# A change to a kernel

A Trainium2 kernel in raw Bass. Each change is traced through the code before it is run; then its result is given, and at the end why.

## The inputs

From the reference program:

~~~python
kernel_name = 'mk_flamingo_gated_d2_seqx_r8_8a2b3d'
~~~

The reference program's inputs, by name, type and shape:

~~~text
x: float32 [16, 64, 256]
ctx_1024: float32 [16, 64, 128]
mask_BxS2_bf1: bool [16, 64]
g_xattn: float32 [2]
g_ffn: float32 [2]
L0_xattn_Wq: float32 [256, 256]
L0_xattn_bq: float32 [256]
L0_xattn_Wk: float32 [128, 256]
L0_xattn_bk: float32 [256]
L0_xattn_Wv: float32 [128, 256]
L0_xattn_bv: float32 [256]
L0_xattn_Wkv_dca: float32 [128, 512]
L0_xattn_bkv_dca: float32 [512]
L0_xattn_qn_w: float32 [16]
L0_xattn_qn_b: float32 [16]
L0_xattn_kn_w: float32 [16]
L0_xattn_kn_b: float32 [16]
L0_xattn_kn_dca_w: float32 [16]
L0_xattn_kn_dca_b: float32 [16]
L0_xattn_Wo: float32 [256, 256]
L0_xattn_bo: float32 [256]
L0_ffn_gate_w: float32 [16, 256]
L0_ffn_Wg: float32 [16, 256, 64]
L0_ffn_Wu: float32 [16, 256, 64]
L0_ffn_Wd: float32 [16, 64, 256]
L0_ffn_sWg: float32 [256, 64]
L0_ffn_sWu: float32 [256, 64]
L0_ffn_sWd: float32 [64, 256]
L0_ffn_shared_gate_w: float32 [256, 1]
L1_xattn_Wq: float32 [256, 2048]
L1_xattn_Wk: float32 [128, 1024]
L1_xattn_Wv: float32 [128, 1024]
L1_xattn_Wo: float32 [2048, 256]
L1_ffn_lut: float32 [16]
L1_ffn_gate_idx: int32 [688, 256]
L1_ffn_up_idx: int32 [688, 256]
L1_ffn_down_idx: int32 [256, 688]
~~~

## The kernel

This version passes the check below. Parts that the changes do not touch are left out, as marked.

~~~python
from contextlib import ExitStack
import numpy as np
import concourse.bass as bass
from concourse import mybir
ALU = mybir.AluOpType
ACT = mybir.ActivationFunctionType
F32 = mybir.dt.float32
F32R = mybir.dt.float32r
BF16 = mybir.dt.bfloat16
I32 = mybir.dt.int32
U32 = mybir.dt.uint32
U8 = mybir.dt.uint8
AX = mybir.AxisListType.X
P = 128
B, S, D = 16, 64, 256
DV = 128
GROUPS = 4
TG = B * S // GROUPS
BG = TG // S
# ... lines 20 to 23 left out
MAIN = S - DCA
PARTS = ((0, MAIN), (MAIN, S))
# ... lines 26 to 59 left out
    def up(self):
        self.n += 1
        return self.sem, 1
    def at(self, g, n):
        return self.sem, g * self.per_group + (n + self.base)
    def last(self, g):
        return self.sem, self.n + self.base
def build(nc, a):
    ctx = ExitStack()
    with ctx:
# ... lines 70 to 75 left out
        ps = ctx.enter_context(nc.psum_tensor("ps", [P, 8, 512], F32))[:]
        x = sb("x", [P, GROUPS * TILES, D])
        ctx_T = sb("ctx_T", [P, B * S])
# ... lines 79 to 87 left out
        mask_row8 = sb("mask_row8", [1, B * S], U8)
# ... lines 89 to 123 left out
        def bc_last(v, n):
            return v.unsqueeze(2).broadcast_to([v.shape[0], v.shape[1], n])
# ... lines 126 to 146 left out
        sgu_lo, sd_lo, wr_lo = wS(wS_lo)
        def wF(w):
            n = DC * FC * P
            return (w[:, 0:n].rearrange("p (c n) -> p c n", c=DC), w[:, n:2 * n].rearrange("p (c n) -> p c n", c=DC),
                    w[:, 2 * n:2 * n + FC * D].rearrange("p (c n) -> p c n", c=FC))
        fg_hi, fu_hi, fd_hi = wF(wB_hi)
        fg_lo, fu_lo, fd_lo = wF(wB_lo)
        waited = sem("waited")
        const_in, gates_in, x0_in, x_in, ctxT_in, vec_in, lut_in, mask_in = (
            sem(n) for n in ("const_in", "gates_in", "x0_in", "x_in", "ctxT_in", "vec_in", "lut_in", "mask_in"))
        wA1_in, wA2_in, wS_in, sel_in, setup_pool, setup_act, setup_dve, out_done = (
            sem(n) for n in ("wA1_in", "wA2_in", "wS_in", "sel_in", "setup_pool", "setup_act", "setup_dve", "out_done"))
        ident_ready, mask_cleared = sem("ident_ready"), sem("mask_cleared")
        front = signals("front", stat=4, var_ready=1, rstd_ready=1, xn_ready=2, xT_done=1, hi_ready=1, lo_ready=1)
        A = signals("A", dve=5, act=1, ctx_hi=2, ctx_lo=2, kv_done=2, q_done=1, v_ready=2, offset_ready=TILES,
                    squared=2, grp_var=1, grp_guess=1, scaled=2, qT_done=2, kT_ready=2,
                    qx_ready=2, scores_done=1, maxed=4, shifted=2, exp_ready=2, summed=4, recip_ready=2,
                    probs_ready=4, pT_done=2, pT_ready=2, pv_done=1, an_hi=1, an_lo=1,
                    o_done=1, x_done=1, prep_hi=1, prep_lo=2)
        centred, wA_hi_ready, wA_lo_ready = sem("centred"), sem("wA_hi_ready"), sem("wA_lo_ready")
        A_prep_in = sem("A_prep_in")
        ident_A_ready, tg_ready = sem("ident_A_ready"), sem("tg_ready")
        bias_hi_ready, bias_lo_ready = sem("bias_hi_ready"), sem("bias_lo_ready")
        ctxT0_in, x1_in, cols_in = sem("ctxT0_in"), sem("x1_in"), sem("cols_in")
        padded, sel_ready, vec2_in = sem("padded"), sem("sel_ready"), sem("vec2_in")
        wv_hi_ready, wv_lo_ready = sem("wv_hi_ready"), sem("wv_lo_ready")
        CH = EC + 1
        Bp = signals("B", dve=12, logits_done=1, shifted=1, exp_ready=1, gate_ready=1, comb_ready=2,
                     combT_done=1, combT_hi=1, combT_lo=1, gu_done=CH, tanh_ready=CH, h1=CH, h2=CH, bc_done=CH,
                     h3=CH, h_hi=CH, h_lo=CH, out_done=1, x_done=TILES, join_done=4, join_hi=4, join_lo=4)
        B_prep_in = sem("B_prep_in")
# ... lines 178 to 184 stand in the diff
        Dp = signals("D", gu_done=FC, tanh_ready=FC, h1=FC, h3=FC, h_hi=FC, h_lo=FC, out_done=TILES,
                     x_done=TILES)
        free_at_start = [s.start_at(n) for s, n in ((A["x_done"], 1), (Bp["x_done"], 1), (C["x_done"], 1),
                                                    (Dp["x_done"], 1), (Bp["join_lo"], 1), (Bp["h2"], 3), (Dp["h3"], 3))]
        def front_stats(dve, f, g):
            for t in range(TILES):
                nc.vector.bn_stats(stats[:, t, :], x[:, g * TILES + t, :]).then_inc(*front["stat"].up())
            for t in range(TILES):
                dve.wait_ge(*front["stat"].at(f, t + 1))
                dve.sem_inc(waited, 1)
                nc.vector.bn_aggr(mv[:, t, :], stats[:, t, :]).then_inc(*front["stat"].up())
            dve.wait_ge(*front["stat"].at(f, 4))
            nc.vector.tensor_scalar(ve, mv[:, :, 1], 1e-5, None, ALU.add).then_inc(*front["var_ready"].up())
        def front_norm(dve, f, g):
            dve.wait_ge(*front["rstd_ready"].at(f, 1))
            for t in range(TILES):
                nc.vector.tensor_scalar(xn[:, t, :], x[:, g * TILES + t, :], mv[:, t, 0:1], rstd[:, t:t + 1],
                                        ALU.subtract, ALU.mult).then_inc(*front["xn_ready"].up())
        def front_dve(dve, f, g):
            front_stats(dve, f, g)
            front_norm(dve, f, g)
        def front_pool(pool, f):
            pool.wait_ge(*front["var_ready"].at(f, 1))
            nc.gpsimd.tensor_tensor(rstd, ve, expo, ALU.pow).then_inc(*front["rstd_ready"].up())
        def front_pool_offset(pool, f):
            front_pool(pool, f)
            pool.wait_ge(*front["rstd_ready"].at(f, 1))
            pool.sem_inc(waited, 1)
            for t in range(TILES):
                nc.gpsimd.tensor_scalar(offset[:, t:t + 1], mv[:, t, 0:1], rstd[:, t:t + 1], -1.0, ALU.mult,
                                        ALU.mult).then_inc(*A["offset_ready"].up())
# ... lines 216 to 251 left out
        probs = take(TILES * 1024).rearrange("p (t k n) -> p t k n", t=TILES, n=S)
# ... lines 253 to 260 left out
        kT = take(DC * BG * S).rearrange("p (k n) -> p k n", n=S)
        qx = take(2 * DC * TG).rearrange("p (k h n) -> p k h n", h=2, n=S)
# ... lines 263 to 317 left out
        def pe_A_scores(pe, n):
            pe.wait_ge(*A["kT_ready"].at(n, 2))
            pe.wait_ge(*A["qx_ready"].at(n, 2))
            for c in range(DC):
                for b in range(BG):
                    k = c * BG + b
                    for p in range(PAIRS0):
                        r = slice(32 * p, 32 * p + 32)
                        last = nc.tensor.matmul(ps[:, p, k * S:(k + 1) * S], qx[r, k].rearrange("p h n -> p (h n)"),
                                                kT[r, k], start=k == 0, stop=False, skip_group_check=True)
            last.then_inc(*A["scores_done"].up())
        def pe_A_shift(pe, g, t):
            pe.wait_ge(*A["maxed"].at(g, 2 * t + 2))
            for c in range(2):
                o = ps[:, 2 * t + c, :].rearrange("p (k n) -> p k n", n=S)
                for i, (lo, hi) in enumerate(PARTS):
                    first = 16 * i + 8 * c
                    last = nc.tensor.matmul(o[:, :, lo:hi], ident_A, bc_last(neg_maxA[:, t, first:first + 8], hi - lo),
                                            start=False, stop=True, skip_group_check=True)
            last.then_inc(*A["shifted"].up())
# ... lines 338 to 357 left out
        def act_A_qk(act, n):
            act.wait_ge(*A["qT_done"].at(n, 1))
            for h in range(2):
                nc.scalar.activation(qx[:, :, h, :], ps[:, QT, :].rearrange("p (k n) -> p k n", n=S), ACT.Identity,
# ... lines 362 to 369 left out
        def dve_A_var(dve, n, order):
# ... lines 371 to 376 left out
            nc.vector.tensor_scalar(gvar, gssq, 1.0 / HD0, 1e-6, ALU.mult, ALU.add).then_inc(*A["grp_var"].up())
        def dve_A_scale(dve, n):
            dve.wait_ge(*A["grp_guess"].at(n, 1))
            nc.vector.tensor_tensor(gsq, guess, guess, ALU.mult).then_inc(*A["dve"].up())
            dve.wait_ge(*A["dve"].at(n, 3))
            nc.vector.scalar_tensor_tensor(out=gfix, in0=gsq, scalar=-0.5, in1=gvar, op0=ALU.mult,
                                           op1=ALU.mult).then_inc(*A["dve"].up())
            dve.wait_ge(*A["dve"].at(n, 4))
            nc.vector.scalar_tensor_tensor(out=grs, in0=gfix, scalar=1.5, in1=guess, op0=ALU.add,
                                           op1=ALU.mult).then_inc(*A["dve"].up())
            dve.wait_ge(*A["dve"].at(n, 5))
            r = grs.rearrange("p (t k h) -> p t k h", t=TILES, k=2)
            for k, v in enumerate((ps[:, Q_BANK, :].rearrange("p (t n) -> p t n", t=TILES), ps[:, KV:KV + 2, 0:D])):
                if k:
                    dve.wait_ge(*A["v_ready"].at(n, 2))
                nc.vector.tensor_tensor(qk4[:, :, k, :].rearrange("p t (h n) -> p t h n", n=HD0),
                                        v.rearrange("p t (h n) -> p t h n", n=HD0),
                                        r[:, :, k, :].unsqueeze(3).broadcast_to([P, TILES, H0, HD0]),
                                        ALU.mult).then_inc(*A["scaled"].up())
        def dve_A_k(dve, n):
            dve.wait_ge(*A["qT_done"].at(n, 2))
            for i, (lo, hi) in enumerate(PARTS):
                nc.vector.tensor_scalar(kT[:, :, lo:hi], ps[:, KT, :].rearrange("p (k n) -> p k n", n=S)[:, :, lo:hi],
                                        cols[:, 2 + 2 * i:3 + 2 * i], cols[:, 3 + 2 * i:4 + 2 * i],
                                        ALU.mult, ALU.add).then_inc(*A["kT_ready"].up())
        def pe_A_probs(pe, g, t):
            pe.wait_ge(*A["probs_ready"].at(g, 2 * t + 2))
# ... lines 404 to 407 left out
        def pe_A_values(pe, g, part):
# ... lines 409 to 412 left out
            for i in part:
                for h in range(2):
                    for p in range(PAIRS0):
                        for b in range(2):
                            r = slice(S * b, S * b + S)
                            last = nc.tensor.matmul(ps[32 * p:32 * p + 32, values_bank(g, b), i * S:(i + 1) * S],
                                                    v2[g % 2][r, i % TILES, i // TILES * PAIRS0 + p, h],
                                                    pT[r, p // 2, p % 2 * 4 + i, h * S:(h + 1) * S],
# ... lines 421 to 428 left out
        def act_A_exp(act, g, t):
            act.wait_ge(*A["shifted"].at(g, t + 1))
            nc.scalar.activation(split_tokens(probs[:, t]), split_tokens(ps[:, 2 * t:2 * t + 2, :]), ACT.Exp,
                                 scale=HD0 ** -0.5).then_inc(*A["exp_ready"].up())
# ... lines 433 to 440 left out
        def attended(g):
            first, last = values_bank(g, 0), values_bank(g, 1)
            return ps[:, first:last + 1:last - first, 0:DC * P].rearrange("p b (i n) -> p b i n", n=S)
        def by_batch(v):
            return split_tokens(v).rearrange("p (i b n) -> p b i n", b=2, n=S)
# ... lines 446 to 455 left out
        def dve_A_top(dve, g, t):
            dve.wait_ge(*A["scores_done"].at(g, 1))
            s = split_tokens(ps[:, 2 * t:2 * t + 2, :]).rearrange("p (k n) -> p k n", n=S)
            for i, (lo, hi) in enumerate(PARTS):
                nc.vector.tensor_reduce(neg_maxA[:, t, 16 * i:16 * i + 16], s[:, :, lo:hi], AX,
                                        ALU.max, negate=True).then_inc(*A["maxed"].up())
        def dve_A_sum(dve, g, t):
            dve.wait_ge(*A["exp_ready"].at(g, t + 1))
            for i, (lo, hi) in enumerate(PARTS):
                nc.vector.tensor_reduce(smA[:, t, 16 * i:16 * i + 16], probs[:, t, :, lo:hi], AX,
                                        ALU.add).then_inc(*A["summed"].up())
            dve.wait_ge(*A["summed"].at(g, 2 * t + 2))
            nc.vector.reciprocal(rcA[:, t, :], smA[:, t, :]).then_inc(*A["recip_ready"].up())
# ... lines 469 to 474 left out
        def dve_A_add(dve, g):
            dve.wait_ge(*A["o_done"].at(g, 1))
            xg = x[:, g * TILES:(g + 1) * TILES, :]
            nc.vector.scalar_tensor_tensor(out=xg, in0=ps[:, out_bank(g), :].rearrange("p (t n) -> p t n", t=TILES),
                                           scalar=tg[:, 0:1], in1=xg, op0=ALU.mult,
                                           op1=ALU.add).then_inc(*A["x_done"].up())
        def pool_A_scale(pool, g, t):
            pool.wait_ge(*A["recip_ready"].at(g, t + 1))
            for i, (lo, hi) in enumerate(PARTS):
                v = probs[:, t, :, lo:hi]
                nc.gpsimd.tensor_tensor(v, v, bc_last(rcA[:, t, 16 * i:16 * i + 16], hi - lo),
                                        ALU.mult).then_inc(*A["probs_ready"].up())
# ... lines 487 to 581 left out
        def act_A_start(act):
            for half in range(2):
                r = slice(half * S, half * S + S)
# ... lines 585 to 631 left out
        def dve_A_start(dve):
            def centre(v, first, n):
# ... lines 634 to 636 left out
                nc.vector.tensor_scalar(mean, mean, 1.0 / HD0, None, ALU.mult).then_inc(centred, 1)
                dve.wait_ge(centred, first + 2)
                nc.vector.tensor_tensor(h, h, bc_last(mean, HD0), ALU.subtract).then_inc(centred, 1)
# ... lines 640 to 660 left out
            nc.vector.tensor_tensor(bias_r[S:P, 0:3 * D], bias[S:P, 0:3 * D], bias_r[S:P, 0:3 * D].bitcast(F32),
                                    ALU.subtract).then_inc(bias_lo_ready, 1)
            dve.wait_ge(bias_hi_ready, 2)
            nc.vector.tensor_tensor(bias_r[S:P, b_out], bias[S:P, b_out], bias_r[S:P, b_out].bitcast(F32),
# ... lines 665 to 667 left out
            nc.vector.tensor_scalar(q_scale, parity, cols[:, 0:1], None, ALU.mult).then_inc(setup_dve, 1)
            nc.vector.tensor_scalar(q_shift, parity, cols[:, 1:2], None, ALU.mult).then_inc(setup_dve, 1)
# ... lines 670 to 749 left out
        eq = take(TILES * E * TOPK).rearrange("p (t n k) -> p t n k", t=TILES, k=TOPK)
        wsum, wrec, whalf, sgate = (take(TILES) for _ in range(4))
        th, h1, h2, h3 = ([take(TG) for _ in range(3)] for _ in range(4))
        take_r = carver(workr)
        h_hi, h_lo = ([take_r(TG) for _ in range(3)] for _ in range(2))
        comb_rows = take_r(TG)
        combT_hi, combT_lo = comb_rows[0:E + 1], comb_rows[LOWER:LOWER + E + 1]
        sel = take_r((EC + 1) * P).rearrange("p (k n) -> p k n", k=EC + 1)
        JOIN = ((wM_hi, wM_lo), (wM_hi, wM_lo), (wN_hi, wN_lo), (wN_hi, wN_lo))
        def rows_B(k):
            return P if k < EC else F
        def gate_of(k):
            return ps[:, (3, 4, 1)[k % 3], 0:TG]
        def up_of(k):
            return ps[:, (3, 4, 1)[k % 3], TG:2 * TG]
        def spread_of(k):
            return ps[:, (5, 2)[k % 2], 0:TG]
        def gate_B(g, k):
            bank = (6, 5, 4, 1, 0, 3, 1, 4, 3)[k] if g == 0 else (3, 4, 1)[k % 3]
            return ps[:, bank, 0:TG]
        def up_B(g, k):
            bank = (6, 5, 4, 1, 0, 3, 1, 4, 3)[k] if g == 0 else (3, 4, 1)[k % 3]
            return ps[:, bank, TG:2 * TG] if k < EC else ps[F:2 * F, bank, 0:TG]
        def logits_B(g):
            return ps[:, 2 if g else 4, 0:TILES * NL]
        def combT_B(g):
            return ps[0:E + 1, 6, TG:2 * TG]
        def pe_B_logits(pe, g):
            x_split(pe, 4 + g)
            for t in range(TILES):
                for c in range(DC):
                    last = mm3(logits_B(g)[:, t * NL:(t + 1) * NL], xT_hi[:, c, t * P:(t + 1) * P],
# ... lines 782 to 788 stand in the diff
                    for c in range(DC):
                        last = mm3(o, w_hi[:, k // 2, c, col],
                                   w_lo[:, k // 2, c, col], xT_hi[:, c, :], xT_lo[:, c, :], c == 0, c == DC - 1)
            else:
                for c in range(DC):
                    last = mm3(gate_B(g, k), sgu_hi[:, c, :], sgu_lo[:, c, :], xT_hi[:, c, :],
                               xT_lo[:, c, :], c == 0, c == DC - 1)
            last.then_inc(*Bp["gu_done"].up())
        def pe_B_comb(pe, g):
            pe.wait_ge(*Bp["x_done"].at(g, 0))
            pe.wait_ge(*Bp["comb_ready"].at(g, 2))
            for t in range(TILES):
                last = nc.tensor.transpose(combT_B(g)[:, t * P:(t + 1) * P], comb[:, t, :], ident)
            last.then_inc(*Bp["combT_done"].up())
        def pe_B_spread(pe, g, k):
            if k == 0:
                pe.wait_ge(*Bp["combT_hi"].at(g, 1))
                pe.wait_ge(*Bp["combT_lo"].at(g, 1))
            if k >= 2:
                pe.wait_ge(*Bp["h3"].at(g, k - 1))
            o = spread_of(k)
            nc.tensor.matmul(o, sel[:, k, :], comb_rows, start=True, stop=True).then_inc(*Bp["bc_done"].up())
        def pe_B_down(pe, g, k):
            pe.wait_ge(*Bp["h_hi"].at(g, k + 1))
            pe.wait_ge(*Bp["h_lo"].at(g, k + 1))
            d_hi, d_lo = (ed_hi[:, k // 2, k % 2, :], ed_lo[:, k // 2, k % 2, :]) if k < EC else (sd_hi, sd_lo)
            for t in range(TILES):
                last = mm3(ps[:, 6 + t, 0:D], h_hi[k % 3][:, t * P:(t + 1) * P],
                           h_lo[k % 3][:, t * P:(t + 1) * P], d_hi, d_lo, k == 0, k == EC)
            if k == EC:
                last.then_inc(*Bp["out_done"].up())
        def pe_B_join(pe, g, r):
            if r == 0:
                pe.wait_ge(B_prep_in, g * 16)
            pe.wait_ge(*Bp["join_lo"].at(g, r))
            join_products(stage, 0, r)
        def pe_AB(pe):
            a, g = GROUPS - 1, 0
            pe.wait_ge(setup_dve, 6)
            pe.wait_ge(setup_act, 1)
            pe_A_values(pe, a - 1, range(2, 4))
            pe.wait_ge(*A["prep_lo"].at(0, 2))
            x_split(pe, 4 + g)
            pe_B_gate_up(pe, g, 0)
            pe_B_logits(pe, g)
            pe_A_shift(pe, a, 0)
            pe_A_shift(pe, a, 1)
            pe.wait_ge(*A["an_lo"].at(a - 1, 1))
            pe_A_out(pe, a - 1)
# ... lines 838 to 849 stand in the diff
            pe.wait_ge(sel_ready, 2)
            pe.wait_ge(*Bp["h2"].at(g, 3))
            pe_B_spread(pe, g, 0)
            pe.wait_ge(*A["an_lo"].at(a, 1))
            pe_B_spread(pe, g, 1)
            pe_A_out(pe, a)
            pe.wait_ge(*A["x_done"].at(a, 0))
            pe_B_down(pe, g, 0)
            pe_B_spread(pe, g, 2)
            pe.wait_ge(*A["x_done"].at(GROUPS, 0))
            for k in range(5, EC):
                if k == 6:
                    pe.wait_ge(*A["prep_lo"].at(3, 2))
                pe_B_gate_up(pe, g, k)
                pe_B_spread(pe, g, k - 2)
                pe_B_down(pe, g, k - 4)
            pe_B_gate_up(pe, g, EC)
            pe.wait_ge(*Bp["h2"].at(g, 5))
            front_pe(pe, 5, 0)
            for k in range(EC - 4, EC - 1):
                pe_B_spread(pe, g, k + 2)
                pe_B_down(pe, g, k)
            pe_B_down(pe, g, EC - 1)
            pe_B_down(pe, g, EC)
        def pe_B(pe, g):
# ... lines 875 to 882 stand in the diff
            pe_B_spread(pe, g, 1)
            pe_B_join(pe, g, 1)
            pe_B_gate_up(pe, g, 4)
            pe_B_down(pe, g, 0)
            pe_B_spread(pe, g, 2)
            pe_B_down(pe, g, 1)
            pe_B_spread(pe, g, 3)
            for k in range(5, EC + 1):
                pe_B_gate_up(pe, g, k)
                if k == 5:
                    pe_B_join(pe, g, 2)
                if k == EC:
                    pe.wait_ge(*Bp["join_lo"].at(g, 3))
                    front_pe(pe, 5 + g, 0)
                pe_B_down(pe, g, k - 3)
                pe_B_spread(pe, g, k - 1)
            pe_B_down(pe, g, EC - 2)
            pe_B_spread(pe, g, EC)
            pe.wait_ge(*front["lo_ready"].at(5 + g, 1))
            pe_B_join(pe, g, 3)
            pe_B_down(pe, g, EC - 1)
# ... lines 904 to 909 stand in the diff
        def act_B_router(act, g):
            act.wait_ge(*Bp["shifted"].at(g, 1))
            nc.scalar.activation(ex, ex, ACT.Exp).then_inc(*Bp["exp_ready"].up())
            nc.scalar.activation(sgate, lgs[:, :, E], ACT.Tanh, scale=0.5).then_inc(*Bp["gate_ready"].up())
        def act_B_comb(act, g):
            act.wait_ge(*Bp["combT_done"].at(g, 1))
            nc.scalar.copy(combT_hi, combT_B(g)).then_inc(*Bp["combT_hi"].up())
        def act_B_upper(act, g, k):
            act.wait_ge(*Bp["h3"].at(g, k + 1))
            n = rows_B(k)
            nc.scalar.copy(h_hi[k % 3][0:n], h3[k % 3][0:n]).then_inc(*Bp["h_hi"].up())
        def join_of(g, r):
            return (ps[:, 0, :] if g else joined[:, r]).rearrange("p (h n) -> p h n", h=2)
        def act_B_join(act, g, r):
            if g:
                act.wait_ge(*Bp["join_done"].at(g, r + 1))
            elif r == 0:
                act.wait_ge(*A["x_done"].at(GROUPS, 0))
                act.wait_ge(joined_dve, 2)
            w = JOIN[r][0][:, bass.ds(g * HG + 2 * (r % 2), 2), :]
            nc.scalar.copy(w, join_of(g, r)).then_inc(*Bp["join_hi"].up())
        def act_AB(act):
            a, g = GROUPS - 1, 0
            nc.scalar.preload_act_table_set("exp_and_others")
            act_B_tanh(act, g, 0)
            act_A_exp(act, a, 0)
# ... lines 936 to 943 stand in the diff
            act_B_comb(act, g)
            act_B_upper(act, g, 0)
            act_B_tanh(act, g, 4)
            act_B_upper(act, g, 1)
            for k in range(5, EC):
                act_B_tanh(act, g, k)
                act_B_upper(act, g, k - 3)
                act_B_join(act, g, k - 5)
            act_B_tanh(act, g, EC)
            act_B_upper(act, g, EC - 3)
            front_upper(act, 5, 0)
            for k in range(EC - 2, EC + 1):
                act_B_upper(act, g, k)
            act_B_join(act, g, 3)
        def act_B(act, g):
# ... lines 959 to 966 stand in the diff
                act_B_tanh(act, g, k)
                act_B_upper(act, g, k - 2)
                if k in (3, 5):
                    act_B_join(act, g, k // 2)
            front_upper(act, 5 + g, 0)
            act_B_upper(act, g, EC - 1)
            act_B_upper(act, g, EC)
            act_B_join(act, g, 3)
        def dve_B_gated(dve, g, k):
            n = rows_B(k)
            dve.wait_ge(*Bp["tanh_ready"].at(g, k + 1))
            nc.vector.scalar_tensor_tensor(out=h1[k % 3][0:n], in0=th[k % 3][0:n], scalar=1.0,
                                           in1=gate_B(g, k)[0:n], op0=ALU.add,
                                           op1=ALU.mult).then_inc(*Bp["h1"].up())
            dve.wait_ge(*Bp["h1"].at(g, k + 1))
            nc.vector.tensor_tensor(h2[k % 3][0:n], h1[k % 3][0:n], up_B(g, k), ALU.mult).then_inc(*Bp["h2"].up())
        def dve_B_weighted(dve, g, k):
            n = rows_B(k)
            dve.wait_ge(*Bp["h2"].at(g, k + 1))
            dve.wait_ge(*Bp["bc_done"].at(g, k + 1))
            nc.vector.tensor_tensor(h3[k % 3][0:n], h2[k % 3][0:n], spread_of(k)[0:n],
                                    ALU.mult).then_inc(*Bp["h3"].up())
        def dve_B_join(dve, g, r):
            dve.wait_ge(*Bp["join_hi"].at(g, r + 1))
            hi, lo = (w[:, bass.ds(g * HG + 2 * (r % 2), 2), :] for w in JOIN[r])
            nc.vector.tensor_tensor(lo, join_of(g, r),
                                    hi.bitcast(F32), ALU.subtract).then_inc(*Bp["join_lo"].up())
        def dve_B_logits(dve, g):
            dve.wait_ge(*Bp["logits_done"].at(g, 1))
            nc.vector.tensor_copy(lgs, logits_B(g).rearrange("p (t n) -> p t n", t=TILES)
                                  ).then_inc(*Bp["dve"].up())
        def dve_B_choice(dve, g):
# ... lines 999 to 1003 left out
            nc.vector.tensor_tensor(ex, lgs[:, :, 0:E], m8[:, :, 0:1].broadcast_to([P, TILES, E]),
                                    ALU.subtract).then_inc(*Bp["shifted"].up())
# ... lines 1006 to 1015 left out
        def dve_B_weights(dve, g):
            dve.wait_ge(*Bp["dve"].last(g))
            dve.wait_ge(*Bp["exp_ready"].at(g, 1))
            nc.vector.tensor_tensor(wsel, ex, chosen, ALU.mult).then_inc(*Bp["dve"].up())
# ... lines 1020 to 1024 left out
            nc.vector.tensor_scalar(whalf, wrec, 0.5, None, ALU.mult).then_inc(*Bp["dve"].up())
            dve.wait_ge(*Bp["dve"].last(g))
            nc.vector.tensor_tensor(comb[:, :, 0:E], wsel, bc_last(whalf, E), ALU.mult).then_inc(*Bp["comb_ready"].up())
            dve.wait_ge(*Bp["gate_ready"].at(g, 1))
            nc.vector.tensor_scalar(comb[:, :, E], sgate, 0.25, 0.25, ALU.mult, ALU.add).then_inc(*Bp["comb_ready"].up())
# ... lines 1030 to 1033 left out
        def dve_B_add(dve, g):
            dve.wait_ge(*Bp["out_done"].at(g, 1))
            for t in range(TILES):
                xt = x[:, g * TILES + t, :]
                nc.vector.scalar_tensor_tensor(out=xt, in0=ps[:, 6 + t, 0:D], scalar=tg[:, 1:2], in1=xt,
                                               op0=ALU.mult, op1=ALU.add).then_inc(*Bp["x_done"].up())
            dve.wait_ge(*Bp["x_done"].at(g, TILES))
        def dve_AB(dve):
# ... lines 1042 to 1048 left out
            dve_B_choice(dve, g)
            dve_A_add(dve, a - 1)
            dve_B_weights(dve, g)
            dve_B_gated(dve, g, 0)
            dve_B_gated(dve, g, 1)
            dve_B_gated(dve, g, 2)
            front_stats(dve, 5, 1)
            dve_A_lower(dve, a)
            dve_B_comb(dve, g)
            dve_B_weighted(dve, g, 0)
            dve_B_gated(dve, g, 3)
            dve_B_weighted(dve, g, 1)
            dve_B_gated(dve, g, 4)
            dve_A_add(dve, a)
            front_norm(dve, 5, 1)
            for k in range(5, EC):
                dve_B_weighted(dve, g, k - 3)
                dve_B_gated(dve, g, k)
                dve_B_join(dve, g, k - 5)
            dve_B_weighted(dve, g, EC - 3)
            dve_B_gated(dve, g, EC)
            dve_B_weighted(dve, g, EC - 2)
            front_lower(dve, 5, 0)
            dve_B_weighted(dve, g, EC - 1)
            dve_B_weighted(dve, g, EC)
            dve_B_join(dve, g, 3)
            dve_B_add(dve, g)
        def dve_B(dve, g):
            front_stats(dve, 5 + g, after(g))
            dve_B_logits(dve, g)
            dve_B_choice(dve, g)
# ... lines 1080 to 1088 stand in the diff
                dve_B_weighted(dve, g, k - 2)
                dve_B_gated(dve, g, k)
                if k in (3, 5):
                    dve_B_join(dve, g, k // 2)
            dve_B_weighted(dve, g, EC - 1)
            front_lower(dve, 5 + g, 0)
            dve_B_weighted(dve, g, EC)
            dve_B_join(dve, g, 3)
            dve_B_add(dve, g)
        def pool_B(pool, g):
            front_pool(pool, 5 + g)
            for k in range(EC + 1):
                n = rows_B(k)
                pool.wait_ge(*Bp["h_hi"].at(g, k + 1))
                nc.gpsimd.tensor_tensor(h_lo[k % 3][0:n], h3[k % 3][0:n], h_hi[k % 3][0:n].bitcast(F32),
                                        ALU.subtract).then_inc(*Bp["h_lo"].up())
        def sp_B(sp, g):
            sp.dma_start(stage, a["wC"][bass.ds(g, 1)].rearrange("o p n -> p (o n)")).then_inc(B_prep_in, 16)
            sp.wait_ge(B_prep_in, g * 16)
            sp.sem_inc(waited, 1)
            sp.wait_ge(*Bp["join_done"].at(g, 4))
            sp.sem_inc(waited, 1)
        take = carver(work)
        qt = take(PAIRS1 * 2 * TG).rearrange("p (j b h n) -> p j b h n", j=PAIRS1, b=BG, h=2)
        pC = take(2 * 512).rearrange("p (s k n) -> p s k n", s=2, k=8)
        smC, rcC = (take(4 * 8).rearrange("p (s n) -> p s n", s=4) for _ in range(2))
        bits = take(4 * RMAX).bitcast(I32).rearrange("p (b n) -> p b n", b=4)
        lev = take(8 * RMAX).rearrange("p (j n) -> p j n", j=8)
        take_r = carver(workr)
        pT_hi, pT_lo = (take_r(TILES * 512).rearrange("p (t n) -> p t n", t=TILES) for _ in range(2))
        cx_hi, cx_lo = (take_r(TILES * DV).rearrange("p (t n) -> p t n", t=TILES) for _ in range(2))
# ... lines 1120 to 1142 left out
                for c in range(DC):
                    last = mm3(q_of(n)[:, h * TG:(h + 1) * TG], wM_hi[:, hh, c * DV:(c + 1) * DV],
                               wM_lo[:, hh, c * DV:(c + 1) * DV], xT_hi[:, c, :], xT_lo[:, c, :],
                               c == 0, c == DC - 1)
            last.then_inc(*C["q_done"].up())
        def pe_C_start(pe):
            x_split(pe, 8)
            pe_C_query(pe, 0, 0)
            pe.wait_ge(*Bp["x_done"].at(GROUPS, 0))
            for n in range(1, PAIRS1):
                pe_C_query(pe, 0, n)
        def pe_C(pe, g, more):
            def scores(u, s):
                if u == 0 and s == 0:
                    pe.wait_ge(*C["mask_ready"].at(g, 2))
                if u:
                    pe.wait_ge(*C["exp_ready"].at(g, s + 1))
                nc.tensor.matmul(ps[:, 3 + s, :], ones_row, mask_rows.rearrange("p a n -> p (a n)"),
                                 start=True, stop=False)
                pe.wait_ge(*C["q_ready"].at(g, u * PAIRS1 + 2 * s + 2))
                for jj in range(2):
                    for b in range(BG):
                        k = jj * BG + b
                        last = nc.tensor.matmul(ps[:, 3 + s, k * S:(k + 1) * S],
                                                qt[:, 2 * s + jj, b].rearrange("p h n -> p (h n)"),
                                                ctx_g[:, b * S:(b + 1) * S], start=False, stop=k == 7)
                last.then_inc(*C["scores_done"].up())
            def shift(u, s):
                n = 2 * u + s
                pe.wait_ge(*C["maxed"].at(g, n + 1))
                nc.tensor.matmul(ps[:, 3 + s, :].rearrange("p (k n) -> p k n", k=8), ident_r, bc_last(neg_max[:, n, :], S),
# ... lines 1174 to 1180 stand in the diff
                    pe.wait_ge(*C["z_lo"].at(g, BG))
                for k in range(4):
                    last = nc.tensor.transpose(ps[:, TURNED[u][s], k * P:(k + 1) * P],
                                               pC[:, s, 2 * k:2 * k + 2, :].rearrange("p a b -> p (a b)"), ident)
                last.then_inc(*C["pT_done"].up())
            def mix(u, t):
                n = u * BG + 2 * t
                if u == 0 and t == 0:
                    pe.wait_ge(*C["cx_lo"].at(g, 1))
                    pe.wait_ge(*C["q_ready"].at(g, 2 * PAIRS1))
                if t == 0:
                    pe.wait_ge(*C["pT_lo"].at(g, 2 * u + 2))
                if u:
                    pe.wait_ge(*C["z_lo"].at(g, n - 2))
                top, low = slice(0, S), slice(S, 2 * S)
                nc.tensor.matmul(z_of(n, more), cx_hi[top, t, :], pT_hi[top, t, :], start=True, stop=False)
                nc.tensor.matmul(z_of(n + 1, more), cx_hi[low, t, :], pT_hi[low, t, :], start=True, stop=False)
                nc.tensor.matmul(z_of(n, more), cx_hi[top, t, :], pT_lo[top, t, :], start=False, stop=False)
                nc.tensor.matmul(z_of(n + 1, more), cx_hi[low, t, :], pT_lo[low, t, :], start=False, stop=False)
                nc.tensor.matmul(z_of(n, more), cx_lo[top, t, :], pT_hi[top, t, :], start=False,
                                 stop=True).then_inc(*C["z_done"].up())
                nc.tensor.matmul(z_of(n + 1, more), cx_lo[low, t, :], pT_hi[low, t, :], start=False,
                                 stop=True).then_inc(*C["z_done"].up())
            def output(u, t, heads):
                if heads[0] == 0:
                    pe.wait_ge(*C["z_lo"].at(g, u * BG + 2 * t + 2))
                    if t == 0:
                        pe.wait_ge(*C["x_done"].at(g, u))
                for h in heads:
                    hh = u * HALF + h
                    last = mm3(ps[:, 2, t * D:(t + 1) * D], z_hi[:, h, t * P:(t + 1) * P],
# ... lines 1212 to 1262 left out
        def act_C(act, g, more):
            def exps(u, s):
                act.wait_ge(*C["shifted"].at(g, 2 * u + s + 1))
                if u:
                    act.wait_ge(*C["pT_done"].at(g, s + 1))
                nc.scalar.activation(split_tokens(pC[:, s]), ps[:, 3 + s, :], ACT.Exp,
                                     scale=HD1 ** -0.5).then_inc(*C["exp_ready"].up())
# ... lines 1270 to 1276 left out
            def upper_z(u, k):
# ... lines 1278 to 1280 left out
                nc.scalar.copy(z_hi[:, :, k * S:(k + 1) * S],
# ... lines 1282 to 1295 left out
            act.wait_ge(*C["scores_done"].at(g, 1))
            act_C_query(act, g, 4)
            act_C_query(act, g, 5)
            act.wait_ge(*C["scores_done"].at(g, 2))
# ... lines 1300 to 1313 left out
            if more:
# ... lines 1315 to 1319 left out
                act.wait_ge(*C["scores_done"].at(g, 3))
# ... lines 1321 to 1323 left out
                act.wait_ge(*C["scores_done"].at(g, 4))
# ... lines 1325 to 1341 left out
        def dve_C_context(dve, g):
            nc.vector.tensor_scalar(mask_rows[0:1], mask_row8[:, bass.ds(g * TG, TG)].unsqueeze(1)
                                    .broadcast_to([1, 2, TG]), -1.0, MASKED, ALU.add, ALU.mult
# ... lines 1345 to 1347 left out
            for t in range(TILES):
                nc.vector.tensor_scalar(ctx_n[:, t, :], ctx_n[:, t, :], mask_n[:, bass.ds(g * TILES + t, 1)], None,
                                        ALU.mult).then_inc(*C["ctx_masked"].up())
# ... lines 1351 to 1353 left out
        def dve_C(dve, g, more):
            def top(u, s):
                n = 2 * u + s
                dve.wait_ge(*C["scores_done"].at(g, n + 1))
                sc = ps[:, 3 + s, :].rearrange("p (k n) -> p k n", k=8)
                nc.vector.tensor_reduce(neg_max[:, n, :], sc, AX, ALU.max, negate=True).then_inc(*C["maxed"].up())
            def sums(u, s):
                n = 2 * u + s
                dve.wait_ge(*C["exp_ready"].at(g, n + 1))
                nc.vector.tensor_reduce(smC[:, n, :], pC[:, s], AX, ALU.add).then_inc(*C["summed"].up())
                dve.wait_ge(*C["summed"].at(g, n + 1))
                nc.vector.reciprocal(rcC[:, n, :], smC[:, n, :]).then_inc(*C["recip_ready"].up())
# ... lines 1366 to 1372 left out
            def lower_z(u, k):
                dve.wait_ge(*C["z_hi"].at(g, u * BG + k + 1))
                nc.vector.tensor_tensor(z_lo[:, :, k * S:(k + 1) * S],
                                        z_of(u * BG + k, more).rearrange("p (h n) -> p h n", h=HALF),
                                        z_hi[:, :, k * S:(k + 1) * S].bitcast(F32),
                                        ALU.subtract).then_inc(*C["z_lo"].up())
            def add(u):
# ... lines 1380 to 1383 left out
                nc.vector.scalar_tensor_tensor(out=xg, in0=ps[:, 2, :].rearrange("p (t n) -> p t n", t=TILES),
                                               scalar=tg[:, 2:3], in1=xg, op0=ALU.mult,
                                               op1=ALU.add).then_inc(*C["x_done"].up())
            def take_bits(r, which):
# ... lines 1388 to 1390 left out
                elif which[0] == 0:
# ... lines 1392 to 1400 left out
                    step = 1 << i
                    left, right = (lev[:, k::2 * step, 0:n] for k in (0, step))
                    m = bits[:, i + 1:i + 2, 0:n].broadcast_to([P, 4 // step, n])
                    if i:
                        dve.wait_ge(*C["chosen"].at(g, 3 * r + i))
                    else:
                        dve.wait_ge(*C["bits"].at(g, 4 * r + 4))
                    dve.sem_inc(waited, 1)
                    nc.vector.copy_predicated(left, m, right).then_inc(*C["chosen"].up())
            every = (0, 1, 2, 3)
            top(0, 0)
            take_bits(0, every)
            top(0, 1)
            sums(0, 0)
            front_norm(dve, 9 + g, after(g))
            sums(0, 1)
            choose(0, (0,))
            if more:
                front_stats(dve, 10 + g, after(g + 1))
            lower_probs(0)
            choose(0, (1,))
            top(1, 0)
            choose(0, (2,))
            take_bits(1, (0,) if more else every)
            lower_z(0, 0)
            lower_z(0, 1)
            top(1, 1)
            sums(1, 0)
            lower_z(0, 2)
            lower_z(0, 3)
            sums(1, 1)
# ... lines 1432 to 1437 stand in the diff
            if not more:
                add(0)
            choose(1, (0, 1, 2) if more else (1, 2))
            take_bits(2, (0,))
            for k in range(BG):
                lower_z(1, k)
            if more:
                add(0)
            take_bits(2, (1, 2, 3))
            if more:
                dve_C_context(dve, g + 1)
            else:
                dve_D_hidden(dve, 0, 0)
                dve_D_hidden(dve, 0, 1)
            choose(2, (0, 1, 2))
            if not more:
                dve_D_hidden(dve, 0, 2)
            add(1)
# ... lines 1456 to 1466 stand in the diff
                if r and steps[0] == 0:
                    pool.wait_ge(*C["dec_lo"].at(g, r))
                pool.sem_inc(waited, 1)
                for j in steps:
                    nc.gpsimd.tensor_scalar(lev[:, j, 0:n], bits[:, 0, 0:n], lut_step[:, j:j + 1],
                                            lut[:, 2 * j:2 * j + 1], ALU.mult, ALU.add).then_inc(*C["level1"].up())
            def lower(r):
                pool.wait_ge(*C["dec_hi"].at(g, r + 1))
                nc.gpsimd.tensor_tensor(decoded((fg_lo, fu_lo, fd_lo), g, r), shape_r(lev[:, 0, 0:ROUNDS[r]], r),
                                        decoded((fg_hi, fu_hi, fd_hi), g, r).bitcast(F32),
                                        ALU.subtract).then_inc(*C["dec_lo"].up())
            front_pool(pool, 9 + g)
            level1(0, range(POOL_LEVEL1))
            scale(0)
            level1(1, range(1, POOL_LEVEL1))
            lower(0)
            level1(1, (0,))
            scale(1)
            level1(2, range(1, POOL_LEVEL1))
            lower(1)
            level1(2, (0,))
            if not more:
                pool_D_lower(pool, 0, 0)
                pool_D_lower(pool, 0, 1)
            lower(2)
            pool.wait_ge(*C["dec_lo"].at(g, 3))
        def sp_C_start(sp):
            sp.dma_start(ctx_n, a["ctx_n"][0:TILES].rearrange("t p n -> p t n")).then_inc(C_nat_in, 16)
            sp.dma_start(idx, a["idx"][0:1].rearrange("o p n -> p (o n)")).then_inc(C_idx_in, 16)
        def sp_C(sp, g, more):
            sp.wait_ge(C_nat_in, g * 16 + 16)
# ... lines 1498 to 1590 left out
        def dve_D_hidden(dve, g, k):
            n = rows_D(k)
            dve.wait_ge(*Dp["tanh_ready"].at(g, k + 1))
            nc.vector.scalar_tensor_tensor(out=fh1[k % 3][0:n], in0=fth[k % 3][0:n], scalar=1.0,
                                           in1=gate_of(k)[0:n], op0=ALU.add,
                                           op1=ALU.mult).then_inc(*Dp["h1"].up())
            dve.wait_ge(*Dp["h1"].at(g, k + 1))
            if k >= 3:
                dve.wait_ge(*Dp["h_lo"].at(g, k - 2))
            nc.vector.scalar_tensor_tensor(out=fh3[k % 3][0:n], in0=fh1[k % 3][0:n], scalar=0.5,
                                           in1=up_of(k)[0:n], op0=ALU.mult,
                                           op1=ALU.mult).then_inc(*Dp["h3"].up())
        def dve_D(dve, g, more):
# ... lines 1604 to 1615 left out
            for t in range(TILES):
                dve.wait_ge(*Dp["out_done"].at(g, t + 1))
                xt = x[:, g * TILES + t, :]
                nc.vector.scalar_tensor_tensor(out=xt, in0=ps[:, 6 + t, 0:D], scalar=tg[:, 3:4], in1=xt,
                                               op0=ALU.mult, op1=ALU.add).then_inc(*Dp["x_done"].up())
# ... lines 1621 to 1637 left out
        def _(sp):
# ... lines 1639 to 1648 left out
            for b in range(2):
                for (lo, hi), v in zip(PARTS, (a["vec_main"], a["vec_last"])):
                    sp.dma_start(bias[b * S + lo:b * S + hi, b_kv], v.partition_broadcast(hi - lo)
# ... lines 1652 to 1767 left out
def laid_out(i):
    f = {}
    f["x"] = i["x"].reshape(GROUPS * TILES, P, D)
    c = i["ctx_1024"].reshape(B * S, DV)
# ... lines 1772 to 1801 left out
    up = [i[n].T.reshape(DC, P, GROUPS, IG).transpose(2, 1, 0, 3).reshape(GROUPS, P, -1)
          for n in ("L1_ffn_gate_idx", "L1_ffn_up_idx")]
# ... lines 1804 to 1808 left out
    f["mask_row"] = m.reshape(1, B * S)
# ... lines 1810 to 1823 left out
def kernel(**inputs):
# ... lines 1825 to 1833 left out
    return r.results[0]["out"].reshape(B, S, D)
~~~

## The check

Each version is built for the chip and then run in the instruction-level simulator with its race detector on. The run must end, and the outputs must be finite and agree with the reference within bounds. A version can fail by a data race, a semaphore race, a deadlock, NaN or inf, wrong values, a read of memory that it has not written, or a refusal by the build. The simulator fills memory that was never written with NaN and refuses most reads of bytes that still belong to an earlier tile. The race detector takes semaphore waits and drains, with what follows from them, as order. Queue order serves between TensorE's matmuls and transposes, except in the row-tile case below; on another engine it does not order a compute instruction's write after an earlier compute instruction's read, whatever the distance. It also counts as data races, when nothing orders them, two engines on one PSUM bank and 32-partition quadrant, reads included; two matmuls from different row tiles of one tiling mode into one bank and quadrant; and two Pool instructions in which different Q7 cores both read or both write the same 16 partitions, the cores being counted from each operand's start partition. A wait on an engine's compute instruction covers its earlier compute instructions. Most reads of SBUF or PSUM bytes last written under another tensor's name are refused, padding included.

## Change 1, to the kernel above

~~~diff
--- before.py
+++ after.py
@@ -178,7 +178,7 @@
         wC0_qk_in, wC0_vo_in = sem("wC0_qk_in"), sem("wC0_vo_in")
         joined_act, joined_dve = sem("joined_act"), sem("joined_dve")
         C = signals("C", mask_ready=2, ctx_masked=TILES, cx_hi=1, cx_lo=1, q_done=2 * PAIRS1, q_ready=2 * PAIRS1,
-                    scores_done=4, maxed=4, shifted=4, exp_ready=4, summed=4, recip_ready=4, probs_ready=4,
+                    scores_done=4, maxed=4, shifted=4, exp_ready=4, summed=4, recip_ready=4, probs_ready=3, probs_last=1,
                     pT_done=4, pT_hi=4, pT_lo=4, z_done=2 * BG, z_hi=2 * BG, z_lo=2 * BG, out_done=2, x_done=2,
                     bits=4 * 3, level1=8 * 3, chosen=3 * 3, dec_hi=3, dec_lo=3)
         C_nat_in, C_idx_in = sem("C_nat_in"), sem("C_idx_in")
@@ -782,7 +782,10 @@
                                xT_lo[:, c, t * P:(t + 1) * P], wr_hi[:, c, :], wr_lo[:, c, :], c == 0, c == DC - 1)
             last.then_inc(*Bp["logits_done"].up())
         def pe_B_gate_up(pe, g, k):
-            pe.wait_ge(*Bp["h2"].at(g, k - 2))
+            if g:
+                pe.wait_ge(*Bp["h2"].at(g, k - 2))
+            elif k >= 6:
+                pe.wait_ge(*Bp["h2"].at(g, (4, 3, 6)[k - 6]))
             if k < EC:
                 col = slice(k % 2 * P, k % 2 * P + P)
                 for o, w_hi, w_lo in ((gate_B(g, k), eg_hi, eg_lo), (up_B(g, k), eu_hi, eu_lo)):
@@ -838,12 +841,13 @@
             pe_B_gate_up(pe, g, 1)
             pe.wait_ge(*A["prep_lo"].at(1, 2))
             pe.wait_ge(*Bp["dve"].at(g, 1))
+            pe_B_gate_up(pe, g, 2)
             pe_A_probs(pe, a, 0)
-            pe_B_gate_up(pe, g, 2)
             pe_A_probs(pe, a, 1)
             pe.wait_ge(*A["pT_ready"].at(a, 1))
             pe_B_gate_up(pe, g, 3)
             pe_A_values(pe, a, range(4))
+            pe.wait_ge(*Bp["h2"].at(g, 1))
             pe_B_comb(pe, g)
             pe.wait_ge(*A["prep_lo"].at(2, 2))
             pe_B_gate_up(pe, g, 4)
@@ -875,8 +879,8 @@
             pe_B_logits(pe, g)
             pe_B_gate_up(pe, g, 0)
             pe_B_gate_up(pe, g, 1)
+            pe_B_gate_up(pe, g, 2)
             pe_B_join(pe, g, 0)
-            pe_B_gate_up(pe, g, 2)
             pe_B_comb(pe, g)
             pe_B_gate_up(pe, g, 3)
             pe_B_spread(pe, g, 0)
@@ -904,6 +908,8 @@
             pe_B_down(pe, g, EC)
         def act_B_tanh(act, g, k):
             act.wait_ge(*Bp["gu_done"].at(g, k + 1))
+            if k >= 3:
+                act.wait_ge(*Bp["h1"].at(g, k - 2))
             n = rows_B(k)
             nc.scalar.activation(th[k % 3][0:n], gate_B(g, k)[0:n], ACT.Tanh,
                                  scale=0.5).then_inc(*Bp["tanh_ready"].up())
@@ -936,8 +942,8 @@
             act_A_exp(act, a, 1)
             act_B_tanh(act, g, 1)
             act_B_router(act, g)
+            act_B_tanh(act, g, 2)
             act_A_probs(act, a, 0)
-            act_B_tanh(act, g, 2)
             act_A_probs(act, a, 1)
             act_B_tanh(act, g, 3)
             act_A_upper(act, a)
@@ -959,8 +965,8 @@
             act_B_tanh(act, g, 0)
             act_B_router(act, g)
             act_B_tanh(act, g, 1)
+            act_B_tanh(act, g, 2)
             act_B_join(act, g, 0)
-            act_B_tanh(act, g, 2)
             act_B_comb(act, g)
             act_B_upper(act, g, 0)
             for k in range(3, EC + 1):
@@ -1080,9 +1086,9 @@
             dve_B_weights(dve, g)
             dve_B_gated(dve, g, 0)
             dve_B_gated(dve, g, 1)
+            dve_B_gated(dve, g, 2)
             dve_B_join(dve, g, 0)
             dve_B_comb(dve, g)
-            dve_B_gated(dve, g, 2)
             dve_B_weighted(dve, g, 0)
             front_norm(dve, 5 + g, after(g))
             for k in range(3, EC + 1):
@@ -1174,7 +1180,7 @@
                                  start=False, stop=True, skip_group_check=True).then_inc(*C["shifted"].up())
             def turn_probs(u, s):
                 n = 2 * u + s
-                pe.wait_ge(*C["probs_ready"].at(g, n + 1))
+                pe.wait_ge(*(C["probs_ready"].at(g, n + 1) if n < 3 else C["probs_last"].at(g, 1)))
                 if n == 2:
                     pe.wait_ge(*C["pT_lo"].at(g, 2))
                 if n == 3:
@@ -1432,6 +1438,9 @@
             if more:
                 take_bits(1, (1, 2, 3))
             else:
+                dve.wait_ge(*C["recip_ready"].at(g, 4))
+                nc.vector.tensor_tensor(pC[:, 1], pC[:, 1], bc_last(rcC[:, 3, :], S), ALU.mult).then_inc(
+                    *C["probs_last"].up())
                 choose(1, (0,))
             lower_probs(1)
             front_lower(dve, 9 + g, 3)
@@ -1456,11 +1465,11 @@
             dve.wait_ge(*C["x_done"].at(g, 2))
         def pool_C(pool, g, more):
             def scale(u):
-                for s in range(2):
+                for s in range(2 if more or u == 0 else 1):
                     n = 2 * u + s
                     pool.wait_ge(*C["recip_ready"].at(g, n + 1))
                     nc.gpsimd.tensor_tensor(pC[:, s], pC[:, s], bc_last(rcC[:, n, :], S),
-                                            ALU.mult).then_inc(*C["probs_ready"].up())
+                                            ALU.mult).then_inc(*C["probs_ready" if n < 3 else "probs_last"].up())
             def level1(r, steps):
                 n = ROUNDS[r]
                 pool.wait_ge(*C["bits"].at(g, 4 * r + 1))
~~~

### Trace

1. The hunks, in order.
- `signals("C", ...)`: `probs_ready` goes from 4 to 3 per group; new semaphore `probs_last`, 1 per group.
- `pe_B_gate_up`: for g = 0 the wait on `h2` goes for k < 6 and becomes 4, 3, 6 for k = 6, 7, 8.
- `pe_AB`: gate_up 2 (bank 4) precedes `pe_A_probs(pe, a, 0)`; new wait `h2` 1 before `pe_B_comb` (bank 6).
- `pe_B`: gate_up 2 precedes join 0.
- `act_B_tanh`: new wait `h1.at(g, k - 2)` for k >= 3 (buffer `th`).
- `act_AB`, `act_B`: tanh 2 moves ahead of A_probs 0 and of join 0.
- `dve_B`: gated 2 moves ahead of join 0 and comb.
- `turn_probs`: n = 3 waits `probs_last`.
- `dve_C`, last group: DVE scales `pC[:, 1]` in place. `pool_C`: the matching Pool instruction goes.

2. PSUM banks at g = 0. The tuple `(6, 5, 4, 1, 0, 3, 1, 4, 3)[k]` has 9 entries and `CH = EC + 1`, so k = 8 is EC. Chunks 0 to 5 take distinct banks 6, 5, 4, 1, 0, 3. k = 6 reuses bank 1 of k = 3 and needs the fourth `h2`: the tuple gives 4. k = 7 reuses bank 4 of k = 2 and needs the third: 3. k = 8 reuses bank 3 of k = 5 and needs the sixth: 6. Each `h2` follows tanh_ready of its chunk, so ScalarE's read of the bank is covered too. `free_at_start` gives `h2` an initial 3 and `at` adds the base, so the real values are 7, 6 and 9. The reuse inside chunks is exact.

3. Does another tenant of a bank lose its protection? Bank 4 at k = 2: `logits_B(0)` is bank 4, and its VectorE copy is covered by `pe.wait_ge(*Bp["dve"].at(g, 1))`, which still stands above the moved gate_up 2. Could `pe_A_probs(a, 0)` write bank 4? The old order issued gate_up 2 right after it with `h2.at(0, 0)`, already true at the start, so a shared bank would have destroyed those transposes unread. Bank 1 at k = 3 held scores read by `act_A_exp(a, 0)`. PE has waited `probs_ready` 2, which follows exp and sum, and then `pT_ready` 1. Bank 0 at k = 4 follows the values and the comb. The old wait `h2` 2 there came from VectorE's gated 1, which precedes `dve_A_lower(a)`, so it did not order that read. Bank 3 at k = 5 follows `x_done.at(GROUPS, 0)`. The destination lines of `pe_A_probs`, `values_bank` and `out_bank` are left out.

4. Bank 6: `pe_B_comb` writes `combT_B` there, while chunk 0's gate and up stand in bank 6. Old gate_up 3 waited `h2` 1. That order is now given by the new `pe.wait_ge(*Bp["h2"].at(g, 1))` directly ahead of comb. Gated 0 waits tanh_ready 1, so tanh 0 has read as well. `pe_A_values(a)` stands between gate_up 3 and this wait; were its banks 6 or 5, it would meet unread chunks. Those bank numbers are not printed. Spread 0 in bank 5 still follows `h2` 3.

5. Buffer `th[k % 3]`. Tanh 3 writes `th[0]`, read by the h1 instruction of chunk 0. PE no longer implies it, but ScalarE waits `h1.at(g, 1)`. Tanh 4 waits 2; tanh 8 waits 6, the h1 of chunk 5, which read `th[2]`. All closed. For tanh 0 to 2 of g >= 1, PE's `pe_B_down(EC)` of the previous group waited `h_lo` 9, which follows every h1.

6. Buffer `h1[k % 3]`. Gated 3 writes `h1[0]`, read by the h2 multiply of chunk 0. The old chain ran through PE's `h2` wait; the new ScalarE wait reaches only `h1` 1, issued before that multiply. Is the write open? VectorE itself waits `h1.at(g, 2)` inside gated 1, on an instruction issued after that multiply, and a wait on an engine's compute instruction covers its earlier compute instructions. In general gated k-2 covers the multiply of k-3. This rests on a semaphore, not on queue order.

7. Buffer `h2[k % 3]`. Weighted 0 reads `h2[0]`, then gated 3 issues h1, waits `h1` 4, and only then writes `h2[0]`; the wait covers weighted 0. At k = 7, weighted 4 precedes gated 7 likewise. `h3`, `h_hi` and `h_lo` hang on spread and down: spread 3 is issued after down 0, which waited `h_lo` 1. The gate_up waits played no part there.

8. Deadlock in the AB part. PE gate_up 2 needs `prep_lo` and the logits copy, both required before. ScalarE tanh 2 needs gu_done 3, issued ahead of the PE work that needs `act_A_probs`. Tanh 3 needs `h1` 1: VectorE gated 0 follows `dve_B_weights`, which needs `exp_ready` from the router, earlier on ScalarE. PE's wait on `h2` 1 needs gated 0 only. `dve_A_lower(a)` stands after gated 2, which needs tanh 2, not tanh 3. There is no cycle.

9. Groups g >= 1. PE: gate_up 0, 1, 2, join 0, comb. ScalarE: tanh 0, router, tanh 1, tanh 2, join 0, comb. VectorE: gated 0, 1, 2, join 0, comb. The orders agree. Banks 3, 4, 1 hold chunks 0 to 2, join is in bank 0, logits in 2, combT in 6. Gate_up 2 waits `h2.at(g, 0)`, all of the former group. `if g:` follows the same use as `2 if g else 4` in `logits_B`, which is evaluated for this same g, so the branch resolves alike.

10. Moved tanh 2 writes `th[2]` earlier. Does it overlay an attention buffer still in use? `th[1]` was already written before the router. The carve of the B arena start is left out, so the overlay cannot be traced from print.

11. C, last group. `sums(1, 1)` waits `exp_ready` 4, reduces `pC[:, 1]`, waits `summed` 4, then takes the reciprocal. The new code waits `recip_ready` 4, so both its `rcC` read and its in-place write after the reduce are ordered. Operands are `[P, 8, 64]` fp32 with the broadcast `[P, 8, 64]` reciprocal, all in SBUF at one start partition: legal for VectorE. The u = 0 transposes of `pC[:, 1]` were finished before exp through `pT_done` 2. PE reads after `probs_last.at(3, 1)` = 4.

12. Semaphore values. `probs_ready`: three per group, all Pool, 12 in all. `probs_last`: Pool raises it to 1, 2, 3 in groups 0 to 2, VectorE to 4. Can VectorE's increment come before Pool's third? PE of group 2 waits 3 before its last transposes, and VectorE's `lower_probs(1)` and `add(1)` of group 2 depend on them. The increments are ordered. The named semaphores come to roughly 140 of the 256 on the core, of which some are reserved.

13. Removed Pool work: the wait `recip_ready` 4 goes with it. The next Pool step, `level1(2, range(1, ...))`, waits `bits` 9, raised by `take_bits(2, (0,))`, which VectorE issues after `choose(1, ...)`; the `lev` overwrite stays ordered. Pool's `lower(1)` waits `dec_hi` 2. VectorE's new instruction waits on nothing from Pool, so no cycle appears.

14. Weighing. No printed line yields a fault. The riskiest access is PE running ahead at g = 0 into banks 1, 0 and 6, closed by `pT_ready` 1, by the order after `pe_A_values`, and by the new `h2` 1 wait; for buffers it is `th`, closed by `h1.at(g, k - 2)`. The remaining risk is in unprinted bank choices and overlays. The forecast is a pass.

Verdict before the run: it passes the check (chance of passing: 82 in 100).

### Result

The version passed the check. It also gave the right result on a Trainium2 chip.

## Why change 1 passed

A near version failed with a data race:

~~~text
PsumBankConflict: PSUM bank conflict (core 0): PE WRITE(ps) and the earlier DVE READ(ps) both use PSUM bank 6, partitions 0-31, and nothing orders them: the earlier instruction is DVE instruction #164 and engine PE is only synchronized with DVE instructions through #162.
Prior Instruction I-4871 : DVE TensorTensor wait:S[B_h1]>=1 out=[dt.float32@work_set+1886:[[7800, 128], [1, 256]]] in=[dt.float32@work_set+1118:[[7800, 128], [1, 256]], dt.float32@ps_set+3328:[[4096, 128], [1, 256]]] op=AluOpType.mult  update:S[B_h2]++1
[cut]
~~~

From that version to this one:

~~~diff
--- before.py
+++ after.py
@@ -848,4 +848,5 @@
             pe_B_gate_up(pe, g, 3)
             pe_A_values(pe, a, range(4))
+            pe.wait_ge(*Bp["h2"].at(g, 1))
             pe_B_comb(pe, g)
             pe.wait_ge(*A["prep_lo"].at(2, 2))
~~~

With the change, `pe_B_gate_up` no longer waits on `h2` for k below 6 at g = 0. The old call with k = 3 waited `h2.at(0, 1)`, and that wait also kept `pe_B_comb` off bank 6. Chunk 0's gate and up stand in bank 6, and `combT_B` is `ps[0:E + 1, 6, TG:2 * TG]`, the same columns as `up_B(0, 0)`. The line that keeps it right is `pe.wait_ge(*Bp["h2"].at(g, 1))` just before `pe_B_comb(pe, g)`.

The near version differs only by that line. The earlier access in its message is DVE #164, which waits `B_h1` >= 1, reads `ps_set+3328` = 6 x 512 + 256 and raises `B_h2`: the `h2` multiply of chunk 0 in `dve_B_gated`. PE was synchronized only through #162. The PE instruction is not printed; a write to partitions 0-31 of bank 6 is likely the transpose in `pe_B_comb`.

The rule comes from the check and the message: two engines on one bank and quadrant need an order. The skill page on PSUM says the same pair raises `PSUM_COLLISION` on a chip when the two access the bank and quadrant at the same time. The near version on a chip: not run.

The later reuses are exact: banks 1, 4 and 3 at k = 6, 7, 8 wait for `h2` 4, 3 and 6.

The trace in hindsight. The forecast was right. Step 4 decided it: it named comb's write over unread bank 6, the lost wait of gate_up 3 and the new `h2` 1 wait, which the near version's message confirms. Steps 5 and 6 close `th` and `h1` by semaphores. Recounted: `h2` thresholds 7, 6 and 9 with the base of 3; `probs_last` ends at 4; 137 printed semaphores against "roughly 140". 

Steps 3, 4 and 10 left doubts resting on left-out lines: the banks of `pe_A_probs`, `values_bank` and `out_bank`, and the overlay under `th[2]`. The pass settles these for the checker; the chip run gave the right result.

To carry over. When a wait is removed or relaxed because its own instruction's bank is free, check the later instructions on that queue that relied on it, such as a transpose into a bank whose old contents another engine still reads.
